# A change to a kernel

A Trainium2 kernel in raw Bass. Each change is traced through the code before it is run; then its result is given, and at the end why.

## The inputs

The reference program's inputs, by name, type and shape:

~~~text
x: float32 [3125, 256]
src: int32 [53125]
dst: int32 [53125]
edge_attr_3: float32 [53125, 3]
L0_gnn_W: float32 [256, 256]
L0_gnn_a_src: float32 [8, 32]
L0_gnn_a_dst: float32 [8, 32]
L0_gnn_edge_W: float32 [256, 3]
L0_gnn_edge_b: float32 [256]
L0_gnn_bias: float32 [256]
L1_gnn_W1l: float32 [256, 256]
L1_gnn_b1l: float32 [256]
L1_gnn_W1r: float32 [256, 256]
L1_gnn_W2l: float32 [256, 256]
L1_gnn_b2l: float32 [256]
L1_gnn_W2r: float32 [256, 256]
L1_gnn_W3l: float32 [256, 256]
L1_gnn_b3l: float32 [256]
L1_gnn_W3r: float32 [256, 256]
L2_gnn_W: float32 [256, 256]
L2_gnn_b: float32 [256]
L3_gnn_W0: float32 [256, 256]
L3_gnn_al0: float32 [4, 64]
L3_gnn_ar0: float32 [4, 64]
L3_gnn_b0: float32 [256]
L3_gnn_W1: float32 [256, 256]
L3_gnn_al1: float32 [4, 64]
L3_gnn_ar1: float32 [4, 64]
L3_gnn_b1: float32 [256]
~~~

## The kernel

This version passes the check below. Parts that the changes do not touch are left out, as marked.

~~~python
import concourse.bass as bass
from concourse import mybir
from contextlib import ExitStack
F32 = mybir.dt.float32
I32 = mybir.dt.int32
BF16 = mybir.dt.bfloat16
ALU = mybir.AluOpType
ACT = mybir.ActivationFunctionType
AX = mybir.AxisListType
N, E, D = 3125, 53125, 256
P = 128
FC = D // P
TILES = -(-E // P)
# ... lines 14 to 25 left out
T = 8
NG = TILES // T
SLOTS = T + 1
LAYERS = [("gat_edge", 8, D + 16), ("sum", 0, D), ("sum", 0, D), ("sum", 0, D), ("sum", 0, D),
# ... lines 30 to 55 left out
def is_last(g):
    return isinstance(g, int) and g == NG - 1
def gnn_program(nc, a, out, stop):
    last_stage = NL - 1 if stop is None else stop
    ctx = ExitStack()
    with ctx:
        def sb(name, shape, dt=F32):
            return ctx.enter_context(nc.sbuf_tensor(name, shape, dt))
        def sem(name):
            return ctx.enter_context(nc.semaphore(name))
# ... lines 66 to 77 left out
        bias = sb("bias", [P, 7, FC])
        w_enc = sb("w_enc", [4 * PARTS * PARTS, D], BF16)
        ident = sb("ident", [P, P])
        iota = sb("iota", [P, T * P])
# ... lines 82 to 85 left out
        unit = sb("unit", [P, 1])
# ... lines 87 to 95 left out
        local = sb("local", [P, TILES])
# ... lines 97 to 129 left out
        sum_hot = attr_all[:, :].rearrange("p (b t n) -> p b t n", b=2, t=T)
# ... lines 131 to 159 left out
        ps = ctx.enter_context(nc.psum_tensor("ps", [P, 8, 512], F32))
# ... lines 161 to 174 left out
        gat_ps = [ps[:, 2 + b, 0:D] for b in range(2)]
        gat_den_ps = [ps[0:4, 2 + b, D:D + P] for b in range(2)]
        edge_den_ps = [ps[0:9, 2 + b, D:D + P] for b in range(2)]
        node_ps = [ps[:, 6 + b, 0:D] for b in range(2)]
        gat_node_ps = [ps[:, 6 + b, 0:D + 4] for b in range(2)]
        edge_node_ps = [ps[:, 6 + b, 0:TW] for b in range(2)]
        tables = [nc.dram_tensor(f"table{l}", (NPAD, LAYERS[l][2]), F32, kind="Internal").ap() for l in range(NL)]
        scores = {l: nc.dram_tensor(f"scores{l}", (NPAD, 4 * PARTS), BF16, kind="Internal").ap() for l in (5, 6)}
        in_tiles = nc.dram_tensor("in_tiles", (NG, T * P), BF16, kind="Internal").ap()
        attr_parts = nc.dram_tensor("attr_parts", (4 * PARTS * PARTS, PAD_E), BF16, kind="Internal").ap()
        w_edge_parts = nc.dram_tensor("w_edge_parts", (PARTS, 4, D), BF16, kind="Internal").ap()
        pen_ends = nc.dram_tensor("pen_ends", (2, TILES), F32, kind="Internal").ap()
        pen_rows = nc.dram_tensor("pen_rows", (TILES, PENS), F32, kind="Internal").ap()
        loaded = sem("loaded")
        consts = sem("consts")
        built = sem("built")
        src_landed = [sem(f"src_landed{b}") for b in range(SUM_BUFS)]
        span_landed = [sem(f"span_landed{q}") for q in range(4)]
        high_landed = [sem("high_landed0"), sem("high_landed1")]
        attr_landed = [sem("attr_landed0"), sem("attr_landed1")]
        edge_turned_ready = sem("edge_turned_ready")
        h_ready = sem("h_ready")
        prod_ready = sem("prod_ready")
        reduced = sem("reduced")
        rows_free = sem("rows_free")
        seg_landed = [sem("seg_landed0"), sem("seg_landed1")]
        seg_free = sem("seg_free")
        tables_ready = sem("tables_ready")
        aside = sem("aside")
        turned_hot_ready = sem("turned_hot_ready")
        er_ready = sem("er_ready")
        msg_ready = sem("msg_ready")
        split_step = sem("split_step")
        split_ready = sem("split_ready")
        near_gathered = sem("near_gathered")
        near_turned = sem("near_turned")
        near_held = sem("near_held")
        near_copied = sem("near_copied")
        enc_ready = sem("enc_ready")
        enc_copied = sem("enc_copied")
        tile_ready = sem("tile_ready")
        sum_ready = sem("sum_ready")
        added = sem("added")
        onehot_ready = sem("onehot_ready")
        windows_done = sem("windows_done")
        more_ready = sem("more_ready")
        more_summed = sem("more_summed")
        more_added = sem("more_added")
        node_ready = sem("node_ready")
        node_copied = sem("node_copied")
# ... lines 225 to 230 stand in the diff
        scans_ready = sem("scans_ready")
        last_ready = sem("last_ready")
        carry_ready = sem("carry_ready")
        carryT_ready = sem("carryT_ready")
        shift_ready = sem("shift_ready")
        back_ready = sem("back_ready")
        ex_ready = sem("ex_ready")
        resc_ready = sem("resc_ready")
        resc_copied = sem("resc_copied")
        dve_step = sem("dve_step")
        inv_ready = sem("inv_ready")
        den_bc = sem("den_bc")
        v_ready = sem("v_ready")
        mean_ready = sem("mean_ready")
        c_ready = sem("c_ready")
        sq_ready = sem("sq_ready")
        var_ready = sem("var_ready")
        diag_ready = sem("diag_ready")
        rstd_ready = sem("rstd_ready")
        std_ready = sem("std_ready")
        to_act = sem("to_act")
        from_act = sem("from_act")
        st_ready = sem("st_ready")
        root_ready = sem("root_ready")
        root_held = sem("root_held")
        deg_held = [sem("deg_held0"), sem("deg_held1")]
        mean_held = sem("mean_held")
        inverse_ready = sem("inverse_ready")
        row_ready = sem("row_ready")
        row_out = sem("row_out")
        stored = [sem("stored0"), sem("stored1")]
        passed = sem("passed")
        built_pe = sem("built_pe")
        score_loaded = [sem("score_loaded0"), sem("score_loaded1")]
        x_loaded = [sem(f"x_loaded{i}") for i in range(NCH)]
        class Steps:
            def __init__(self, eng, s):
                self.eng, self.s, self.base, self.k, self.i, self.per = eng, s, 0, 0, 0, 0
            def enter(self, i, per):
                self.i, self.per, self.k = i, per, 0
            def leave(self, turns):
                assert self.k == self.per, (self.k, self.per)
                self.base += turns * self.per
                self.i, self.per, self.k = 0, 0, 0
            def done(self, ins):
                self.k += 1
                ins.then_inc(self.s, 1)
                return self.base + self.i * self.per + self.k
            def wait(self, at):
                self.eng.wait_ge(self.s, at)
# ... lines 281 to 304 left out
                step(NG - SUM_BUFS + j, NG // SUM_BUFS - 1, j)
        class Turns:
            def __init__(self, eng, name):
                self.eng, self.reg = eng, eng.alloc_register(name)
                eng.reg_mov(self.reg, 0)
            def now(self):
                return self.eng.snap(self.reg, min_val=0, max_val=NL * (NG + N // P + 1))
            def next(self):
                self.eng.reg_add(self.reg, self.reg, 1)
        def row_banks(i, s, last):
            nk = CHUNKS[i][1] // P
            if s in ROOT_STAGES and not last:
                return [(6 + k // 2, range(k, min(k + 2, nk))) for k in range(0, nk, 2)]
            return [(4 + k, range(k, k + 1)) for k in range(nk)]
        def further_windows(eng, g, body):
            n = eng.value_load(windows[0:1, bass.ds(g, 1)], min_val=1, max_val=T)
            with eng.If(n > 1):
                with eng.Fori(1, n) as w:
                    body(w)
            eng.end_ifs()
        def tables_stored(eng, c):
            if c >= 0:
                eng.wait_ge(stored[c % 2], STORES[c + 1][c % 2])
        def store_tables(sp, s):
            last = s == last_stage
            def inverse_out(i):
                if s == 0 and i < NCH:
                    lo, n = CHUNKS[i]
                    sp.wait_ge(inv_ready, i + 1)
                    sp.dma_start(inv_row[:, lo:lo + n], inv[8:9, i % 2, 0:n]).then_inc(deg_held[i % 2], 16)
            inverse_out(0)
            inverse_out(1)
            for i, (lo, n) in enumerate(CHUNKS):
                nk, b = n // P, (NCH * (s + 1) + i) % 2
                inverse_out(i + 2)
                sp.wait_ge(row_out, ROWS * (s + 1) + lo // P + nk)
                w = D if last else LAYERS[s + 1][2]
                to = out if last else tables[s + 1]
                sp.dma_start(to[lo:lo + n, :].rearrange("(k p) w -> p k w", p=P), tb(w, b)[:, 0:nk, :]).then_inc(stored[b], 16)
                if not last and s + 1 in scores:
                    sp.wait_ge(split_ready, NCH * (s - 4) + i + 1)
                    sp.dma_start(scores[s + 1][lo:lo + n, :].rearrange("(k p) w -> p k w", p=P),
                                 split[:, b, 0:nk, :]).then_inc(stored[b], 16)
            if last:
                for c in (NCH * (s + 2) - 2, NCH * (s + 2) - 1):
                    tables_stored(sp, c)
        def src_rows(l, par):
            kind, _, W = LAYERS[l]
            at = par * T * (W if kind == "sum" else TW)
            return rows[:, at:at + T * W].rearrange("p (t w) -> p t w", t=T)
# ... lines 355 to 360 stand in the diff
        def gat_loop(eng, step, chain=None, per=0):
            def alone(g):
                step(g, g // SUM_BUFS, g % SUM_BUFS)
                if chain:
                    chain.flat()
            for g in range(SUM_BUFS):
                alone(g)
            body = 2 * SUM_BUFS
            with eng.Fori(0, NG // body - 1) as i:
                if chain:
                    chain.enter(i, 2 * per)
                for j in range(body):
                    step(body * i + SUM_BUFS + j, 2 * i + 1 + j // SUM_BUFS, j % SUM_BUFS)
                if chain:
                    chain.leave(NG // body - 1)
            for g in range(NG - body, NG):
                alone(g)
        def tables_landed(eng, l, par, h):
            eng.wait_ge(seg_landed[par], SEG_BEFORE[l] + SEG_LOADS[l] * (h + 1))
        def next_group(j, h, ahead):
            return (j + ahead) % SUM_BUFS, h + (j + ahead) // SUM_BUFS
        def pair_of(j, h):
            return j % 2, 2 * h + j // 2
        def edge_pe(pe, l, turns, sum_turns):
            mm = nc.tensor.matmul
            H = 8
            TH = T * H
            HS = H * SLOTS
            pe.wait_ge(row_out, ROWS * (l + 1))
            pe.wait_ge(aside, ASIDE + 16)
            def encode(m, j, h, q):
                par, turn = pair_of(j, h)
                if q == 0:
                    pe.wait_ge(attr_landed[par], 16 * (turn + 1))
                if not (q == 0 and isinstance(m, int) and m == 0):
                    pe.wait_ge(enc_copied, 4 * m + q)
                for i in range(2):
                    k = 2 * q + i
                    ins = mm(enc_ps[:, i, :], attr[:, par, k * P:(k + 1) * P], w_enc[:, :], start=True, stop=True)
                ins.then_inc(enc_ready, 1)
            def spread(m, j, h, q):
                par, turn = pair_of(j, h)
                if q == 0:
                    pe.wait_ge(edge_turned_ready, m + 1)
                pe.wait_ge(span_landed[q], 32 * (m + 1))
                if not (q == 0 and isinstance(m, int) and m == 0):
                    pe.wait_ge(prod_ready, 4 * m + q)
                for i in range(2):
                    k = 2 * q + i
                    ins = mm(ps[:, i, 0:TW], edge_turned[:, par, k, :], spans[:, k, :], start=True, stop=True)
# ... lines 411 to 449 left out
            def turn_sums(g, b):
                par = b % 2
                pe.wait_ge(node_copied, g + 1)
                if not (isinstance(g, int) and g == 0):
                    pe.wait_ge(windows_done, g - 1)
# ... lines 455 to 463 left out
            def step(g, h, j):
                n = None if is_last(g) else g + 1
                m = None if n is None or is_last(n) else n + 1
# ... lines 467 to 475 left out
                    spread(*of_m, 1)
                    encode(*of_m, 2)
                if n is not None:
                    edges(n)
                if m is not None:
                    spread(*of_m, 2)
                    encode(*of_m, 3)
                if n is not None:
                    carries(n)
                sums(g, j, 1, range(4, 6))
                sum_tiles(j % 2, j, range(6, 8)).then_inc(node_ready, 1)
                if m is not None:
                    spread(*of_m, 3)
                if n is not None:
                    turn_back(n)
                turn_sums(g, j)
                if n is not None:
                    rescales(n, j + 1)
            for q in range(4):
                encode(0, 0, 0, q)
                spread(0, 0, 0, q)
            encode(1, 1, 0, 0)
            spread(1, 1, 0, 0)
            encode(1, 1, 0, 1)
            turn_scores(0)
            spread(1, 1, 0, 1)
            encode(1, 1, 0, 2)
            edges(0)
            spread(1, 1, 0, 2)
            encode(1, 1, 0, 3)
            carries(0)
            spread(1, 1, 0, 3)
            turn_back(0)
            rescales(0, 0)
            gat_loop(pe, step)
        def sum_pe(pe, l, turns, sum_turns):
            mm = nc.tensor.matmul
            pe.wait_ge(row_out, ROWS * (l + 1))
            mean = l in MEAN_LAYERS
            def turned_inverse(into, row):
                mm(into, row, one[:, :], start=True, stop=True)
            def node_sums_of(par):
                for k in range(T):
                    ins = mm(node_ps[par % 2], sum_hot[:, par % 2, k, :], src_rows(l, par)[:, k, 0:D],
                             start=k == 0, stop=k == T - 1)
                return ins
            def turned(par):
                for f in range(FC):
                    ins = nc.tensor.transpose(sum_ps[par % 2][f], node_sums[:, par % 2, f * P:(f + 1) * P], ident[:, :])
                return ins
            def sum_group(g, h, par):
                rows_landed(pe, l, par, h)
                pe.wait_ge(windows_done, NG * l + g - 1)
                pe.wait_ge(tile_ready, NG * (l - 1) + g + 1)
                if l == MEAN_LAYERS[0]:
                    pe.wait_ge(inverse_ready, g + 1)
                    turned_inverse(ps[:, 0, par:par + 1], inverse_row[par % 2])
                node_sums_of(par).then_inc(node_ready, 1)
                pe.wait_ge(node_copied, NG * l + g + 1)
                turned(par).then_inc(sum_ready, 1)
                def window(w):
                    pe.wait_ge(more_ready, turns.now() + 1)
                    if mean:
                        turned_inverse(ps[:, 1, 0:1], inverse_row[2])
                    node_sums_of(par).then_inc(more_nodes, 1)
                    pe.wait_ge(more_copied, sum_turns.now() + 1)
                    turned(par).then_inc(more_summed, 1)
                    turns.next()
                    sum_turns.next()
                further_windows(pe, g, window)
            sum_loop(pe, sum_group)
        def gat_pe(pe, l, turns, sum_turns):
            mm = nc.tensor.matmul
            H = 4
            TH = T * H
            ag, gl = NG * ATT.index(l), NG * (l - 5)
            pe.wait_ge(row_out, ROWS * (l + 1))
            def spread_scores(n, j, h):
                par = j % 2
                pe.wait_ge(turned_hot_ready, gl + n + 1)
                pe.wait_ge(near_copied, gl + n + 1)
                for k in range(T):
                    for part in range(PARTS):
                        ins = mm(er_ps[:, k * H:(k + 1) * H], turned_hot[:, par, k, :],
                                 near[:, par, k, part * H:(part + 1) * H], start=part == 0, stop=part == PARTS - 1)
                ins.then_inc(er_ready, 1)
            def turn_scores(n):
                wait_alone(pe, al_ready, ag + n + 1)
                nc.tensor.transpose(alT_ps[0:TH, :], al3[:, 0:TH], ident[:, :]).then_inc(alT_ready, 1)
            def edges(n):
                wait_alone(pe, scans_ready, ag + n + 1)
                for j, ends in ((0, fwd[0:TH + 1, P - 1:P]), (1, bwd[0:TH + 1, 0:1])):
                    ins = mm(edge_ps[:, j * H * SLOTS:(j + 1) * H * SLOTS], ends,
                             perm[:, j, :, :].rearrange("p h s -> p (h s)"), start=True, stop=True)
                ins.then_inc(last_ready, 1)
            def carries(n):
                wait_alone(pe, carry_ready, ag + n + 1)
                for j in range(2):
                    ins = mm(carry_ps[0:TH, j:j + 1], carry_th[:, j, 0:TH], one[:, :], start=True, stop=True)
                ins.then_inc(carryT_ready, 1)
            def turn_back(n):
                wait_alone(pe, shift_ready, ag + n + 1)
                nc.tensor.transpose(back_ps[:, 0:TH], shifted[0:TH, :], ident[0:TH, 0:TH]).then_inc(back_ready, 1)
            def rescales(n, par):
                if not (isinstance(n, int) and n == 0):
                    pe.wait_ge(rescaled, ag + n)
# ... lines 582 to 599 left out
            def turn_sums(g, b):
                par = b % 2
                pe.wait_ge(node_copied, NG * l + g + 1)
                pe.wait_ge(windows_done, NG * l + g - 1)
# ... lines 604 to 612 left out
            def step(g, h, j):
                n = None if is_last(g) else g + 1
# ... lines 615 to 623 left out
                if n is not None:
                    turn_back(n)
                    if not is_last(n):
# ... lines 627 to 646 left out
        def node_pe(pe, s):
# ... lines 648 to 652 left out
            if s >= 0:
                pe.wait_ge(added, NG * (s + 1) + 1)
                pe.wait_ge(windows_done, NG * (s + 1))
# ... lines 656 to 752 left out
        def edge_act(act, l):
            H = 8
            TH = T * H
            def hot(g, par, half):
                if half == 0:
                    if isinstance(g, int) and g == 0:
                        act.wait_ge(consts, CONSTS)
                        act.wait_ge(aside, ASIDE)
                    else:
                        act.wait_ge(windows_done, g - 1)
                for k in range(4 * half, 4 * half + 4):
                    ins = nc.scalar.activation(edge_hot[par][:, k, :], iota[:, 0:P], ACT.Abs, scale=-1.0,
                                               bias=local[:, bass.ds(g * T + k, 1)])
                if half == 1:
                    ins.then_inc(hot_step, 1)
                    act.wait_ge(hot_step, g + 1)
                    nc.scalar.activation(edge_hot[par], edge_hot[par], ACT.Relu, scale=-1.0, bias=unit[:, :]).then_inc(onehot_ready, 1)
            def encoded(m, q):
# ... lines 771 to 774 left out
                nc.scalar.activation(enc[:, q % 2, :, :].rearrange("p t (h d) -> p t h d", h=H)[:, :, :, 1:HEAD],
                                     enc_ps.rearrange("p t (h d) -> p t h d", h=H), ACT.Relu).then_inc(enc_copied, 1)
            def weights(n, b):
                act.wait_ge(shift_ready, n + 1)
                nc.scalar.activation(resc_h[b % 2][0:H, :], rescale[0:H, :], ACT.Exp)
                nc.scalar.activation(src_rows(l, b)[:, :, H:H + 1], unit[:, :].unsqueeze(2).broadcast_to([P, T, 1]), ACT.Copy)
# ... lines 781 to 791 left out
            def step(g, h, j):
                n = None if is_last(g) else g + 1
                m = None if n is None or is_last(n) else n + 1
# ... lines 795 to 798 left out
                if n is not None:
                    hot(n, b % 2, 0)
                if m is not None:
                    encoded(m, 2)
                if n is not None:
                    hot(n, b % 2, 1)
# ... lines 805 to 811 left out
            nc.scalar.activation(enc.rearrange("p b t (h d) -> p (b t h) d", h=H)[:, :, 0:1], unit[:, :].unsqueeze(2).broadcast_to([P, 4 * H, 1]), ACT.Copy)
            for q in range(4):
                encoded(0, q)
            hot(0, 0, 0)
            hot(0, 0, 1)
            for q in range(4):
                encoded(1, q)
            weights(0, 0)
            rescales(0, 0)
            gat_loop(act, step)
        def gat_act(act, l):
            H = 4
            TH = T * H
            ag, gl = NG * ATT.index(l), NG * (l - 5)
            def hot(g, par):
                act.wait_ge(windows_done, NG * l + g - 1)
                for k in range(T):
                    ins = nc.scalar.activation(gat_hot[par][:, k, :], iota[:, 0:P], ACT.Abs, scale=-1.0,
                                               bias=local[:, bass.ds(g * T + k, 1)])
                ins.then_inc(hot_step, 1)
                act.wait_ge(hot_step, ag + g + 1)
                nc.scalar.activation(gat_hot[par], gat_hot[par], ACT.Relu, scale=-1.0, bias=unit[:, :]).then_inc(onehot_ready, 1)
            def weights(n, b):
                act.wait_ge(shift_ready, ag + n + 1)
                nc.scalar.activation(resc_h[b % 2][0:H, :], rescale[0:H, :], ACT.Exp)
                act.wait_ge(back_ready, ag + n + 1)
                exponents = back_ps[:, 0:TH].rearrange("p (t h) -> p t h", h=H)
                nc.scalar.activation(gat_ex_ps[b % 2], exponents, ACT.Exp)
                nc.scalar.activation(src_rows(l, b)[:, :, D:D + H], exponents, ACT.Exp).then_inc(ex_ready, 1)
            def near_group(n, par):
                if not (isinstance(n, int) and n < 2):
                    act.wait_ge(er_ready, gl + n - 1)
                nc.scalar.activation(near[:, par, :, :], near_all[:, bass.ds(n * T, T), :], ACT.Copy).then_inc(near_copied, 1)
            def step(g, h, j):
                if not is_last(g):
                    if not is_last(g + 1):
                        near_group(g + 2, j % 2)
                    hot(g + 1, (j + 1) % 2)
                act.wait_ge(node_ready, NG * l + g + 1)
                nc.scalar.activation(gat_sums[:, j % 2, :], gat_node_ps[j % 2], ACT.Copy).then_inc(node_copied, 1)
                if not is_last(g):
                    weights(g + 1, (j + 1) % SUM_BUFS)
            for j in range(4):
                act.wait_ge(near_turned, 4 * (l - 5) + j + 1)
                nc.scalar.activation(near_all.rearrange("p (q j) (c w) -> p j c w q", j=4, w=4)[:, j, :, :, :], near_ps[j % 2],
                                     ACT.Copy).then_inc(near_held, 1)
            act.wait_ge(near_held, 4 * (l - 4))
            near_group(0, 0)
            near_group(1, 1)
            hot(0, 0)
# ... lines 862 to 875 stand in the diff
            last = s == last_stage
            w = D if last else LAYERS[s + 1][2]
            if s in LN_STAGES:
                lb = NCH * LN_STAGES.index(s)
            if s in FROM_ACT_STAGES:
                fb = NCH * FROM_ACT_STAGES.index(s)
            def squares(i):
                n = CHUNKS[i][1]
                act.wait_ge(c_ready, lb + i + 1)
                nc.scalar.activation(t[i % 2][:, :, 0:n], u[i % 2][:, :, 0:n], ACT.Square).then_inc(sq_ready, 1)
            def stds(i):
                nk = CHUNKS[i][1] // P
                act.wait_ge(var_ready, lb + i + 1)
                nc.scalar.activation(std[:, i % 2, 0:nk], ps[:, 2, 0:nk], ACT.Sqrt, bias=eps[:, :]).then_inc(std_ready, 1)
            def middle(i):
                if s not in FROM_ACT_STAGES or i >= NCH:
                    return
                lo, n = CHUNKS[i]
                act.wait_ge(to_act, fb + i + 1)
                if s == 3:
                    ins = nc.scalar.activation(norm[:, lo:lo + n], norm[:, lo:lo + n], ACT.Sqrt)
                if s == 4:
                    for f in range(FC):
                        ins = nc.scalar.activation(t[i % 2][:, f, 0:n], u[i % 2][:, f, 0:n], ACT.Relu, bias=bias[:, 4, f:f + 1])
                if s in (5, 6):
                    ins = nc.scalar.activation(t[i % 2][:, :, 0:n], t[i % 2][:, :, 0:n], ACT.Exp)
                ins.then_inc(from_act, 1)
            def roots_out(i):
                lo, n = CHUNKS[i]
                if s in ROOT_STAGES and not last:
                    act.wait_ge(root_ready, NCH * ROOT_STAGES.index(s) + i + 1)
                    for f in range(FC):
                        if s < 3:
                            ins = nc.scalar.activation(acc[:, f, lo:lo + n], ps[:, 4 + f, 0:n], ACT.Identity,
                                                       bias=bias[:, s + 1, f:f + 1])
                        else:
                            ins = nc.scalar.activation(acc[:, f, lo:lo + n], ps[:, 4 + f, 0:n], ACT.Copy)
                    ins.then_inc(root_held, 1)
            def rows_out(i, half):
                banks = row_banks(i, s, last)
                cut = (len(banks) + 1) // 2
                if half == 0:
                    tables_stored(act, cb + i - 2)
                for b, held in banks[:cut] if half == 0 else banks[cut:]:
                    act.wait_ge(row_ready, rb + ROW_OF[i] + held[-1] + 1)
                    nc.scalar.activation(tb(w, (cb + i) % 2)[:, held[0]:held[-1] + 1, :],
                                         ps[:, b, 0:len(held) * w].rearrange("p (k w) -> p k w", k=len(held)),
                                         ACT.Copy).then_inc(row_out, len(held))
            middle(0)
            if s in LN_STAGES:
# ... lines 926 to 942 left out
        def edge_dve(dve, l, ch, turns, sum_turns):
# ... lines 944 to 949 left out
            def turned_hots(x, j, h):
                par, turn = pair_of(j, h)
                dve.wait_ge(high_landed[par], 16 * (turn + 1))
                V.tensor_scalar(edge_turned[:, par, :, :].rearrange("p t e -> p (t e)"), high_row[:, par, :], rank[:, 0:1],
                                None, ALU.is_equal).then_inc(edge_turned_ready, 1)
# ... lines 955 to 1000 left out
            def messages(g, b, half):
# ... lines 1002 to 1005 left out
                V.tensor_tensor(z, z, x[:, :, 0:H].unsqueeze(3).broadcast_to([P, 4, H, D // H]), ALU.mult).then_inc(msg_ready, 1)
            def rescale_node(g, par):
                node = V.value_load(base[0:1, bass.ds(g, 1)], min_val=0, max_val=N)
                dve.wait_ge(resc_copied, g + 1)
                dve.wait_ge(added, g + 1)
                col = acc[:, :, bass.ds(node, 1)]
                V.tensor_tensor(col, col, resc_f[par][:, :].unsqueeze(2), ALU.mult)
# ... lines 1013 to 1019 left out
            def add_group(g, par):
                node = V.value_load(base[0:1, bass.ds(g, 1)], min_val=0, max_val=N)
                dve.wait_ge(added, g + 1)
                dve.wait_ge(rescaled, g + 1)
                dve.wait_ge(sum_ready, g + 1)
                add_window(node, par).then_inc(added, 1)
                def window(w):
                    for k in range(T):
                        ins = V.tensor_scalar(edge_hot[par][:, k, :], iota[:, bass.ds(w * P, P)],
                                              local[:, bass.ds(g * T + k, 1)], None, ALU.is_equal)
# ... lines 1030 to 1042 left out
                dve.sem_inc(windows_done, 1)
                dve.sem_inc(rows_free, 1)
            def step(g, h, j):
                n = None if is_last(g) else g + 1
                m = None if n is None or is_last(n) else n + 1
                of_n, of_x = next_group(j, h, 1), next_group(j, h, 3)
                messages(g, j, 0)
                if m is not None and not is_last(m):
# ... lines 1051 to 1087 left out
            turned_hots(1, 1, 0)
            turned_hots(2, 2, 0)
            products(1, 0)
            edge_scores(0, 0, 0)
            reductions(1, 0)
            scans(0, 0, 0)
            products(1, 1)
            carry(0, 0)
            reductions(1, 1)
            products(1, 2)
            maxima(0, 0)
            reductions(1, 2)
            products(1, 3)
            reductions(1, 3)
            ch.flat()
            gat_loop(dve, step, ch, EDGE_STEPS)
            add_group(NG - 1, 1)
        def sum_dve(dve, l, turns, sum_turns):
            V = nc.vector
            node_reg = dve.alloc_register(f"node{l}")
            def make_onehot(g, k, w, par):
                return V.tensor_scalar(sum_hot[:, par % 2, k, :], iota[:, 0:P] if w is None else iota[:, bass.ds(w * P, P)],
                                       local[:, bass.ds(g * T + k, 1)], None, ALU.is_equal)
            def add_window(node, par):
                win = acc[:, :, bass.ds(node, P)]
                return V.tensor_tensor(win, win, sums_ps[par % 2], ALU.add)
            def add_group(g, par):
                node = V.value_load(base[0:1, bass.ds(g, 1)], min_val=0, max_val=N)
                dve.wait_ge(added, NG * l + g + 1)
                dve.wait_ge(sum_ready, NG * l + g + 1)
                add_window(node, par).then_inc(added, 1)
                def window(w):
                    start = V.value_load(base[0:1, bass.ds(g, 1)], min_val=0, max_val=N)
                    dve.reg_mov(node_reg, start + w * P)
                    if l in MEAN_LAYERS:
                        V.tensor_copy(inverse_row[2], inv_row[:, bass.ds(V.snap(node_reg, min_val=0, max_val=N), P)])
                    for k in range(T):
                        ins = make_onehot(g, k, w, par)
                    ins.then_inc(more_ready, 1)
                    dve.wait_ge(more_nodes, sum_turns.now() + 1)
                    if l in MEAN_LAYERS:
                        ins = V.tensor_scalar(node_sums[:, par % 2, :], node_ps[par % 2], ps[:, 1, 0:1], None, ALU.mult)
                    else:
                        ins = V.tensor_copy(node_sums[:, par % 2, :], node_ps[par % 2])
                    ins.then_inc(more_copied, 1)
                    sum_turns.next()
                    dve.wait_ge(more_summed, turns.now() + 1)
                    add_window(V.snap(node_reg, min_val=0, max_val=N), par).then_inc(more_added, 1)
                    dve.wait_ge(more_added, turns.now() + 1)
                    turns.next()
# ... lines 1138 to 1157 stand in the diff
            H = 4
            TH = T * H
            HS = H * SLOTS
            ag, gl = NG * ATT.index(l), NG * (l - 5)
            node_reg = dve.alloc_register(f"node{l}")
            grid = lambda x: x[:, 0:TH].rearrange("p (t h) -> p t h", h=H)
            def turned_hots(n, j, h):
                par, turn = pair_of(j, h)
                tables_landed(dve, l, par, turn)
                V.tensor_scalar(turned_hot[:, par, :, :].rearrange("p t e -> p (t e)"), high_row[:, par, :], rank[:, 0:1],
                                None, ALU.is_equal).then_inc(turned_hot_ready, 1)
            def edge_scores(n, b, h):
                rows_landed(dve, l, b, h)
                dve.wait_ge(er_ready, gl + n + 1)
                ch.then(V.tensor_tensor(grid(al), er_ps.rearrange("p (t h) -> p t h", h=H), src_rows(l, b)[:, :, D:D + H], ALU.add))
                V.scalar_tensor_tensor(al3[:, 0:TH], al[:, 0:TH], 0.2, al[:, 0:TH], ALU.mult, ALU.max).then_inc(al_ready, 1)
            def scans(n, par):
                dve.wait_ge(alT_ready, ag + n + 1)
                aT, pn = alT_ps[0:TH, :], pens[0:TH, par, 0:P + 1]
                V.tensor_tensor_scan(fwd[0:TH, :], pn[:, 0:P], aT, -BIG, ALU.add, ALU.max)
                V.tensor_tensor_scan(bwd[0:TH, ::-1], pn[:, 1:P + 1][:, ::-1], aT[:, ::-1], -BIG, ALU.add,
                                     ALU.max).then_inc(scans_ready, 1)
            def carry(n, par):
                dve.wait_ge(last_ready, ag + n + 1)
                pr = gat_pen_row[0:1, par * 2 * HS:(par + 1) * 2 * HS]
                V.tensor_tensor_scan(carry_row[0:1, 0:HS], pr[:, 0:HS], edge_ps[:, 0:HS], -BIG, ALU.add, ALU.max)
                ch.then(V.tensor_tensor_scan(carry_row[0:1, HS:2 * HS][:, ::-1], pr[:, HS:2 * HS][:, ::-1],
                                             edge_ps[:, HS:2 * HS][:, ::-1], -BIG, ALU.add, ALU.max))
                V.tensor_copy(perm[TH:TH + 1, 0, :, 0:1],
                              carry_row[0:1, 0:HS].rearrange("o (h s) -> o h s", h=H)[:, :, T:SLOTS])
                into = carry_row[0:1, 0:2 * (HS + 1)].rearrange("o (j x) -> o j x", j=2)[:, :, 0:HS]
                V.tensor_copy(carry_th[:, :, 0:TH].rearrange("o j (t h) -> o j h t", h=H),
                              into.rearrange("o j (h s) -> o j h s", h=H)[:, :, :, 0:T]).then_inc(carry_ready, 1)
            def maxima(n, par):
                dve.wait_ge(scans_ready, ag + n + 1)
                ch.then(V.tensor_tensor(gat_max_ps, fwd[0:TH, :], bwd[0:TH, :], ALU.max))
                dve.wait_ge(carryT_ready, ag + n + 1)
                for j, into in ((0, gat_max_ps), (1, segmax[0:TH, :])):
                    ch.then(V.scalar_tensor_tensor(into, pens[0:TH, par, P + 1 + j * P:2 * P + 1 + j * P],
                                                   carry_ps[0:TH, j:j + 1], gat_max_ps, ALU.add, ALU.max))
                V.tensor_tensor(shifted[0:TH, :], alT_ps[0:TH, :], segmax[0:TH, :], ALU.subtract)
                V.tensor_scalar(rescale[0:H, :], carry_ps[0:H, 0:1], segmax[0:H, 0:1], 0.0, ALU.subtract,
                                ALU.min).then_inc(shift_ready, 1)
                dve.sem_inc(seg_free, 1)
            def messages(g, b, half):
                if half == 0:
                    dve.wait_ge(ex_ready, ag + g + 1)
                x = src_rows(l, b)[:, 4 * half:4 * half + 4, :]
                V.tensor_tensor(x[:, :, 0:D].rearrange("p t (h d) -> p t h d", h=H), x[:, :, 0:D].rearrange("p t (h d) -> p t h d", h=H),
                                gat_ex_ps[b % 2][:, 4 * half:4 * half + 4, :].unsqueeze(3).broadcast_to([P, 4, H, D // H]), ALU.mult).then_inc(msg_ready, 1)
            def rescale_node(g, par):
                node = V.value_load(base[0:1, bass.ds(g, 1)], min_val=0, max_val=N)
                dve.wait_ge(resc_ready, ag + g + 1)
                dve.wait_ge(added, NG * l + g + 1)
                col = acc[:, :, bass.ds(node, 1)]
                V.tensor_tensor(col, col, gat_resc_ps.unsqueeze(2), ALU.mult)
# ... lines 1214 to 1220 left out
            def add_group(g, par):
                node = V.value_load(base[0:1, bass.ds(g, 1)], min_val=0, max_val=N)
                dve.wait_ge(added, NG * l + g + 1)
                dve.wait_ge(rescaled, ag + g + 1)
                dve.wait_ge(sum_ready, NG * l + g + 1)
                add_window(node, par).then_inc(added, 1)
                def window(w):
                    for k in range(T):
                        ins = V.tensor_scalar(gat_hot[par][:, k, :], iota[:, bass.ds(w * P, P)],
                                              local[:, bass.ds(g * T + k, 1)], None, ALU.is_equal)
# ... lines 1231 to 1241 left out
                dve.sem_inc(windows_done, 1)
                dve.sem_inc(rows_free, 1)
            def step(g, h, j):
                n = None if is_last(g) else g + 1
# ... lines 1246 to 1257 left out
                if n is not None:
                    maxima(n, b % 2)
                    if not is_last(n):
# ... lines 1261 to 1276 left out
        def node_dve(dve, s, ch):
# ... lines 1278 to 1280 left out
            dve.wait_ge(added, NG * (s + 1) + 1)
# ... lines 1282 to 1286 left out
            def both(x):
                return x.unsqueeze(1).broadcast_to([P, FC, x.shape[-1]])
# ... lines 1289 to 1297 left out
            def inputs(i):
# ... lines 1299 to 1306 left out
                if s in ATT:
                    ch.then(V.tensor_tensor(x, acc[:, :, lo:lo + n], ps[:, 0:FC, 0:n], ALU.mult))
                    for f in range(FC):
                        ins = V.scalar_tensor_tensor(x[:, f, :], x[:, f, :], bias[:, s, f:f + 1],
# ... lines 1311 to 1338 left out
            def diagonals(i):
# ... lines 1340 to 1343 left out
                V.scalar_tensor_tensor(diag[:, 0:n].rearrange("p (k n) -> p k n", k=nk),
                                       ident[:, :].unsqueeze(1).broadcast_to([P, nk, P]), float(D),
                                       std[:, i % 2, 4:4 + nk].unsqueeze(2).broadcast_to([P, nk, P]),
# ... lines 1347 to 1399 left out
        def _(sp):
# ... lines 1401 to 1419 left out
            load(bias[:, :, :], a["biases"].rearrange("p (l f) -> p l f", f=FC))
# ... lines 1421 to 1438 left out
            sp.dma_start(w_enc[:, :], w_edge_parts.rearrange("k c d -> (k c) d").unsqueeze(0).broadcast_to([PARTS, PARTS * 4, D])
# ... lines 1440 to 1442 left out
            def edge_tables(x, h, par):
# ... lines 1444 to 1447 left out
                elif not is_last(x):
# ... lines 1449 to 1460 left out
                sp.dma_start(pens[0:T * 8, par, :], pen_rows[bass.ds(x * T, T), :].unsqueeze(1).broadcast_to([T, 8, PENS])
                             ).then_inc(seg_landed[par], 16)
                for j in range(2):
                    at = (2 * par + j) * 8 * SLOTS
                    sp.dma_start(edge_pen_row[0:1, at:at + 8 * SLOTS].rearrange("o (h s) -> o h s", h=8)[:, :, 1 - j:SLOTS - j],
                                 pen_ends[j:j + 1, bass.ds(x * T, T)].unsqueeze(1).broadcast_to([1, 8, T])
                                 ).then_inc(seg_landed[par], 16)
            for l in ATT:
                if l >= n_edge_layers:
                    break
                kind, H, _ = LAYERS[l]
                def seg(g, h, par, l=l, H=H):
                    sp.wait_ge(seg_free, NG * ATT.index(l) + g + 1)
                    sp.dma_start(pens[0:T * H, par, :],
                                 pen_rows[bass.ds(g * T, T), :].unsqueeze(1).broadcast_to([T, H, PENS])).then_inc(seg_landed[par], 16)
                    for j in range(2):
                        at = (2 * par + j) * H * SLOTS
                        sp.dma_start(gat_pen_row[0:1, at:at + H * SLOTS].rearrange("o (h s) -> o h s", h=H)[:, :, 1 - j:SLOTS - j],
                                     pen_ends[j:j + 1, bass.ds(g * T, T)].unsqueeze(1)
                                     .broadcast_to([1, H, T])).then_inc(seg_landed[par], 16)
# ... lines 1481 to 1496 left out
        def _(pool):
# ... lines 1498 to 1501 left out
            one_left.then(nc.gpsimd.iota(iota[:, :], pattern=[[1, T * P]], base=0, channel_multiplier=0,
                                         allow_small_or_imprecise_dtypes=True))
            one_left.then(nc.gpsimd.iota(rank[:, :], pattern=[[0, 1]], base=0, channel_multiplier=1,
# ... lines 1505 to 1530 left out
            for l in range(n_edge_layers):
                kind = LAYERS[l][0]
                if kind == "gat":
# ... lines 1534 to 1536 left out
                if kind == "gat":
# ... lines 1538 to 1541 left out
                for g in range(NG):
                    par = g % ROW_BUFS[l]
                    if kind == "gat" and g == 2:
# ... lines 1545 to 1547 left out
                    for k in range(T):
                        if kind == "gat" and g > 0 and k == T // 2:
# ... lines 1550 to 1554 left out
                        if rests(kind, g, k):
                            wait_alone(pool, src_landed[par], LANDED_BEFORE[l][par] + g // ROW_BUFS[l] * 16 * T + 16 * (k + 1))
        @block.tensor
        def _(pe):
# ... lines 1559 to 1581 left out
            for l in range(n_edge_layers):
                {"gat": gat_pe, "sum": sum_pe, "gat_edge": edge_pe}[LAYERS[l][0]](pe, l, turns, sum_turns)
                node_pe(pe, l)
        @block.scalar
        def _(act):
            node_act(act, -1)
            act.wait_ge(loaded, LOADED)
            for l in range(n_edge_layers):
                if LAYERS[l][0] == "gat_edge":
# ... lines 1591 to 1597 left out
        def _(dve):
            V = nc.vector
            ch = Steps(dve, dve_step)
            dve.sem_inc(added, 1)
            V.memset(mean_w[:, :], 1.0 / D)
            V.memset(eps[:, :], EPS)
            V.memset(unit[:, :], 1.0)
# ... lines 1605 to 1619 left out
            for m in range(FC):
                V.tensor_copy(w_table[0][:, m, 0:8], ps[:, m, 0:8])
                ins = V.tensor_copy(w_table[0][:, m, 8:TW].rearrange("p (h d) -> p h d", h=8)[:, :, 0:1], ps[:, m, 8:16].unsqueeze(2))
# ... lines 1623 to 1631 left out
            V.tensor_tensor(by_group(local), by_group(dst_idx), base[:, :].unsqueeze(2).broadcast_to([P, NG, T]), ALU.subtract)
# ... lines 1633 to 1636 left out
            ch.then(V.tensor_scalar(first_of_tile.unsqueeze(2), of_tile(dst_by_group)[:, :, 0:1], NPAD - P, None, ALU.min))
            V.tensor_tensor(of_tile(in_tile), of_tile(dst_by_group), first_of_tile.unsqueeze(2).broadcast_to([NG, T, P]), ALU.subtract)
            V.tensor_scalar(tile_at[:, :].unsqueeze(2), seg_of_tile[:, :, 1:2], NPAD - P, 4 * PARTS, ALU.min, ALU.mult)
# ... lines 1640 to 1645 left out
            for at, x, y in ((0, slice(1, P + 2), slice(0, P + 1)), (P + 1, slice(1, P + 1), slice(0, 1)),
                             (2 * P + 1, slice(1, P + 1), slice(P + 1, P + 2))):
                a, b = seg_of_tile[:, :, x], seg_of_tile[:, :, y]
                ins = V.tensor_tensor(pens_of_tile[:, :, at:at + a.shape[2]], a, b.broadcast_to(list(a.shape)), ALU.not_equal)
# ... lines 1650 to 1667 left out
            for l in range(n_edge_layers):
                dve.wait_ge(row_out, ROWS * (l + 1))
                if LAYERS[l][0] == "gat_edge":
# ... lines 1671 to 1715 left out
def kernel(**inputs):
# ... lines 1717 to 1722 left out
    for name in INS:
        arr = np.ascontiguousarray(o[name])
        arrays[f"in_{name}"] = arr
        args[name] = nc.dram_tensor(f"in_{name}", arr.shape, mybir.dt.from_np(arr.dtype), kind="ExternalInput").ap()
    out = nc.dram_tensor("out_x", (NPAD, D), F32, kind="ExternalOutput").ap()
# ... lines 1728 to 1730 left out
~~~

## The check

Each version is built for the chip and then run in the instruction-level simulator with its race detector on. The run must end, and the outputs must be finite and agree with the reference within bounds. A version can fail by a data race, a semaphore race, a deadlock, NaN or inf, wrong values, a read of memory that it has not written, or a refusal by the build. The simulator fills memory that was never written with NaN and refuses most reads of bytes that still belong to an earlier tile.

## Change 1, to the kernel above

~~~diff
--- before.py
+++ after.py
@@ -225,6 +225,7 @@
         more_nodes = sem("more_nodes")
         more_copied = sem("more_copied")
         hot_step = sem("hot_step")
+        sum_hot_step = sem("sum_hot_step")
         rescaled = sem("rescaled")
         al_ready = sem("al_ready")
         alT_ready = sem("alT_ready")
@@ -355,6 +356,8 @@
         def rows_landed(eng, l, par, h):
             eng.wait_ge(src_landed[par], LANDED_BEFORE[l][par] + (h + 1) * 16 * T)
         def rests(kind, g, k):
+            if kind == "gat_edge":
+                return k % 4 == 3
             if kind == "sum":
                 return k == T - 1 and g % 2 == 1
             return False
@@ -862,14 +865,25 @@
             weights(0, 0)
             gat_loop(act, step)
         def sum_act(act, l):
+            def hot(g, par):
+                act.wait_ge(windows_done, NG * l + g - 1)
+                for k in range(T):
+                    ins = nc.scalar.activation(sum_hot[:, par % 2, k, :], iota[:, 0:P], ACT.Abs, scale=-1.0,
+                                               bias=local[:, bass.ds(g * T + k, 1)])
+                ins.then_inc(sum_hot_step, 1)
+                act.wait_ge(sum_hot_step, NG * (l - 1) + g + 1)
+                nc.scalar.activation(sum_hot[:, par % 2, :, :], sum_hot[:, par % 2, :, :], ACT.Relu, scale=-1.0,
+                                     bias=unit[:, :]).then_inc(tile_ready, 1)
             def step(g, h, par):
-                act.wait_ge(windows_done, NG * l + g - 1)
+                if not is_last(g):
+                    hot(g + 1, par + 1)
                 wait_alone(act, node_ready, NG * l + g + 1)
                 if l == MEAN_LAYERS[0]:
                     nc.scalar.activation(mean_of[:, bass.ds(g, 1)], ps[:, 0, par:par + 1], ACT.Copy).then_inc(mean_held, 1)
                     wait_alone(act, mean_held, g + 1)
                 nc.scalar.activation(node_sums[:, par % 2, :], node_ps[par % 2], ACT.Copy,
                                      scale=mean_of[:, bass.ds(g, 1)] if l in MEAN_LAYERS else 1.0).then_inc(node_copied, 1)
+            hot(0, 0)
             sum_loop(act, step)
         def node_act(act, s):
             cb, rb = NCH * (s + 1), ROWS * (s + 1)
@@ -1138,20 +1152,18 @@
                 further_windows(dve, g, window)
                 dve.sem_inc(windows_done, 1)
                 dve.sem_inc(rows_free, 1)
-            def hot_group(g, par):
+            def inverse_group(g, par):
                 if l == MEAN_LAYERS[0]:
                     node = V.value_load(base[0:1, bass.ds(g, 1)], min_val=0, max_val=N)
                     V.tensor_copy(inverse_row[par % 2], inv_row[:, bass.ds(node, P)]).then_inc(inverse_ready, 1)
-                V.tensor_tensor(sum_hot[:, par % 2, :, :], iota[:, 0:P].unsqueeze(1).broadcast_to([P, T, P]),
-                                local[:, bass.ds(g * T, T)].unsqueeze(2).broadcast_to([P, T, P]), ALU.is_equal).then_inc(tile_ready, 1)
             def step(g, h, par):
                 if not is_last(g):
-                    hot_group(g + 1, par + 1)
+                    inverse_group(g + 1, par + 1)
                 add_group(g, par)
             if l in MEAN_LAYERS:
                 for b in range(2):
                     dve.wait_ge(deg_held[b], 16 * ((NCH + 1 - b) // 2))
-            hot_group(0, 0)
+            inverse_group(0, 0)
             sum_loop(dve, step)
         def gat_dve(dve, l, ch, turns, sum_turns):
             V = nc.vector
~~~

### Trace

1. The hunks, in order.
- Hunk 1 adds the semaphore `sum_hot_step`.
- Hunk 2 makes `rests` true for `gat_edge` at k = 3 and 7. This touches the Pool wait on `src_landed[par]`.
- Hunk 3 adds `hot` to `sum_act`. ScalarE writes `sum_hot[:, par % 2]` from `iota`, `local` and `unit`, and increments `sum_hot_step` and `tile_ready`. The wait on `windows_done` moves from `step` into `hot`. `hot(0, 0)` runs before the loop.
- Hunk 4 renames `hot_group` to `inverse_group` and drops the VectorE `is_equal` with its `tile_ready` increment.

2. Numbers. TILES = ceil(53125/128) = 416, because 415·128 = 53120. So NG = 52. The sum layers are l = 1..4. By the printed increments, `windows_done` gains one per group, so group g of layer l brings it to 52l + g + 1.

3. `sum_hot_step` and `tile_ready` counts. `hot` runs once before the loop and then for g + 1 = 1..51, which is 52 times a layer.
- Layer 1: hot(0) waits for 1 and hot(51) for 52. Layer 2: hot(0) waits for 53.
- Only ScalarE increments the semaphore, and each wait equals the count just reached.
- `tile_ready` still gains 52 a layer. PE waits `NG * (l - 1) + g + 1`, which the Relu of hot(g) meets.
- One more semaphore is small against the 256 on the core, of which some are reserved. The counts agree.

4. Values. Abs gives |local − iota| and Relu gives max(0, 1 − |·|). For integers this is 1 on equality and 0 otherwise. `sum_hot` is a view of `attr_all`, whose dtype line is left out. Rounding of a difference of 1 or more stays at 1 or more, so the one-hot holds. The bias is an fp32 `[P, 1]` SBUF column, which is a legal pointer operand. The Abs-to-Relu read on one engine has its own wait on `sum_hot_step`.

5. Does hot(g+1) overwrite the slot while group g−1 still uses it? It waits `windows_done >= NG*l + (g+1) − 1 = 52l + g`, which means group g−1 is done.
- hot(1), l = 1: waits for 52, the end of layer 0. Slot 1 has no user yet in this layer.
- hot(2): waits for 53, group 0 done. VectorE reached that after `sum_ready` and after `more_summed` of each further window. PE's matmuls on slot 0 and VectorE's `make_onehot` writes come before those.
- hot(51): waits for 102, group 49 done, slot 1.
- VectorE's `make_onehot` in group g writes slot g % 2 after `sum_ready`, which follows `tile_ready` of hot(g). Inside the layer the slot is ordered.

6. Deadlock? In ScalarE step g, hot(g+1) needs group g−1 done on VectorE. That needs `sum_ready` g−1, which needs `node_copied` g−1 from the previous ScalarE step. No cycle forms.

7. The wait removed from `step`. It was 52l + g − 1 and guarded `node_sums[:, par % 2]` against group g−2. For g < 51 the wait in hot(g+1) is stronger. For g = 51, step 50 ran hot(51) with 52l + 50, the same value as the old wait. The guard survives.

8. `inverse_row` on VectorE is unchanged. The write for g+1 follows `add_group(g−1)`, whose `sum_ready` wait follows PE's `turned_inverse` of g−1 only through PE's in-order matmuls. The Trainium skill, TensorE: Matmul & The Clock Gate, states that matmuls start and end in program order. That closes it.

9. Pool rests. For layer 0, g = 0, k = 3 the wait is `LANDED_BEFORE[0][par] + 0 + 64`, and for k = 7 it is +128.
- The suspicion is that other in-flight gathers on the same `src_landed[par]` could fill the count.
- With one +16 gather per k, as `16 * (k + 1)` and `rows_landed` imply, only k = 0..3 have been issued at the first wait. The value 64 therefore needs all four complete.
- At k = 7 the value is the group's full total. For group 4 with four buffers the waits are 128 + 64 and 128 + 128, each equal to everything issued so far.
- `rows_landed` still waits on group totals. The gather lines are left out, but the printed arithmetic shows no ambiguous value.

10. The first write of a layer, `hot(0, 0)`. The removed VectorE write ran after `dve.wait_ge(row_out, ROWS * (l + 1))`, after VectorE's own `node_dve` of the previous stage, and for mean layers after `deg_held`. The ScalarE write carries only `windows_done >= 52l − 1`.
- For l = 1 that is 51, meaning layer 0's group 50 is done.
- Which earlier accesses touch these bytes? For l ≥ 2: slot 0 was last used by group 50 of layer l−1, done at 52(l−1) + 51 = 52l − 1. The wait covers it exactly.
- Slot 1, group 51, is covered by hot(1) at 52l.
- For l = 1, `attr_all` holds layer 0's `edge_turned`. PE reads it in `spread`, ahead of the rows whose `row_ready` ScalarE waits for in `node_act`.

11. Does program order on ScalarE add more? `sum_act` follows `node_act` of the previous stage.
- There `rows_out` waits on `row_ready` for every chunk. PE raises that after `added` and `windows_done >= NG * (s + 1)` in `node_pe`, so the whole earlier layer lies before hot(0).
- The `row_out` increments that VectorE waited for come from ScalarE's own last copies. ScalarE is therefore at nearly the same point as the old writer.
- The gap that remains is ScalarE's own last copies, which have no completion wait before hot(0). They read PSUM and write `tb(...)`, which SP's store then reads under `stored`.
- The old VectorE write did not wait on `stored` either, so `tb` cannot share bytes with `sum_hot` in a version without races.
- Node-stage buffers `t`, `u` and `diag` might alias `attr_all`, but lines 97 to 159 are left out. Their PE and VectorE uses feed the rows that `row_ready` announces, so ScalarE's waits cover them.

12. First reads on ScalarE. `iota` comes from Pool, while `local` and `unit` come from VectorE in the prologue. `edge_act` waited on `consts` and `aside` before reading the same three names in layer 0, earlier in the same ScalarE stream. No printed line rewrites them afterwards.

13. Dynamic index. `bass.ds(g * T + k, 1)` reaches 51·8 + 7 = 415, inside `local`'s 416 columns. In the loop each group adds eight register-addressed biases on ScalarE. The lines of `sum_loop` are partly left out, so a register total cannot be formed. `hot(g + 1)` is skipped at the static last group, so index 52 never arises.

14. Weighing. No certain fault was found. The riskiest new access is ScalarE's write of `sum_hot` over a slot that PE and VectorE used two groups earlier. The line `act.wait_ge(windows_done, NG * l + g - 1)` closes it, both inside a layer and across layers. The intermediate Pool wait is met only by all gathers issued so far. The remaining risk lies in unseen aliasing of `attr_all` and in register use. The forecast is a pass.

Verdict before the run: it passes the check (chance of passing: 80 in 100).

### Result

The version failed with a data race.

~~~text
PsumBankConflict: PSUM bank conflict (core 0): PE WRITE(ps) and the earlier DVE READ(ps) both use PSUM bank 4, partitions 0-31, and nothing orders them: the earlier instruction is DVE instruction #1746 and engine PE is only synchronized with DVE instructions through #1745.
Prior Instruction I-34974 : DVE TensorTensor out=[dt.float32@acc_set:R[DVE_tmp_34977][[6656, 128], [3328, 2], [1, 128]]] in=[dt.float32@acc_set:R[DVE_tmp_34977][[6656, 128], [3328, 2], [1, 128]], dt.float32@ps_set+2048:[[4096, 128], [512, 2], [1, 128]]] op=AluOpType.add  update:S[added]++1
Current Instruction I-15829 :  PE Matmult wait:S[node_copied]>=156 out=[dt.float32@ps_set+2048:[[4096, 128], [1, 128]]] in=[dt.float32@ident_set:[[128, 128], [1, 128]], dt.float32@rows_set+8448:[[8704, 128], [1, 128]]] start_tensor_calc=True stop_tensor_calc=True is_transpose=True tile_size=(128, 128) tile_position=(0, 0) 
~~~

## Trying a fix

PE's transpose waits for `node_copied>=156` = 52·2 + 51 + 1: `turned` of group 51, layer 2. It rewrites banks 4 and 5, which DVE's `add_window` reads; the same-parity predecessor is group 49. `windows_done >= 154` comes from a `sem_inc`, which does not wait for the add to complete. DVE first waits for that add in group 50. Before the change, `tile_ready` came from DVE's `hot_group(51)`, behind add 49; the removed `is_equal` set off the fault. Earlier groups inherit the order from ScalarE's `hot(g + 1)`, which waits for group g−1's `windows_done`; group 51 has no such call. PE can observe the add's own increment: `added` starts at 1, so `NG * l + g` covers group g−2. `windows_done` remains for further windows.

~~~diff
--- before.py
+++ after.py
@@ -530,4 +530,5 @@
                 rows_landed(pe, l, par, h)
                 pe.wait_ge(windows_done, NG * l + g - 1)
+                pe.wait_ge(added, NG * l + g)
                 pe.wait_ge(tile_ready, NG * (l - 1) + g + 1)
                 if l == MEAN_LAYERS[0]:
~~~

For group 51 of layer 2 PE waits for `added >= 155`: the initial one plus 154 adds, through group 49. Each later increment follows DVE's wait for its predecessor, so the uncounted ones are ordered. Add g−2 needs no PE work of group g, so no cycle forms. Layers 3 and 4 get the same wait. Remaining risks are one more register expression on PE and a second fault in later layers, hidden so far; a pass is likely. Chance of passing: 83 in 100.

The patched version passed the check.

The run confirms the added wait; the patched version was not run on a chip. The wait cures the fault and keeps the one-hots on ScalarE. It stands before `node_sums_of(par)`, so it gives up an overlap of those matmuls with the add of group g−2, though only the transposes need the order. The definitions of `sum_ps` and `sums_ps` are left out, but the pass bears out that the add is group 49's: `added >= 155` counts no later add, and DVE had waited for group 48's add before it issued that one. The `rests` hunk was not tested alone.

## Why change 1 failed

The deciding rule is in the Trainium skill, PSUM — Partial Sum Buffer: an increment made by the sequencer shows that earlier instructions were dispatched, not that they completed. `dve.sem_inc(windows_done, 1)` is such an increment. The old `tile_ready` hung on a VectorE compute instruction behind the add, and so protected the bank. Layer 1 likely escapes through `inverse_ready`, which VectorE still raises.

That page says such an overlap on a chip raises `PSUM_COLLISION` and corrupts the read; all of `hot(51)` lies between, so an actual overlap is uncertain (not run).

The trace in hindsight. No step visited `sum_ps` and `sums_ps`. Step 3 followed the moved `tile_ready` by count alone and ended "The counts agree", never asking what PE learned from an increment made by VectorE. Step 5 read `windows_done` as "group g−1 is done", assuming that a `sem_inc` marks completion. That holds for `sum_hot` and `node_sums`, whose users precede the `sum_ready` and `more_summed` waits, but not for `add_window` itself.

Step 7 reached g = 51 and saw the last look-ahead, but tested only `node_sums` before writing "The guard survives". Step 14 therefore ranked the wrong access as riskiest. The counts in steps 2, 3, 5 and 10 recount correctly. The patched version's run showed no second fault.

To carry over. When a change moves a `then_inc` from one engine to another, list the old engine's earlier accesses that each waiter was ordered behind, and test them on every kind of trip, including a last one where a look-ahead call is skipped. Of an engine's earlier compute, a semaphore raised by its `sem_inc` covers only what that engine had already waited for or drained, not an earlier instruction whose completion it neither waited for nor drained.
